# A change to a kernel

A Trainium2 kernel in Tile. Each change is traced through the code before it is run; then its result is given, and at the end why.

## The inputs

From the reference program:

~~~python
kernel_name = 'mk_decoder_preln_d2_seqx_r4_b738e9'
~~~

The reference program's inputs, by name, type and shape:

~~~text
x: float32 [8, 256, 512]
ctx_2048: float32 [8, 256, 512]
L0_attn_Wq: float32 [512, 512]
L0_attn_bq: float32 [512]
L0_attn_Wk: float32 [512, 512]
L0_attn_bk: float32 [512]
L0_attn_Wv: float32 [512, 512]
L0_attn_bv: float32 [512]
L0_attn_Wo: float32 [512, 512]
L0_attn_bo: float32 [512]
L0_xattn_ssm_kernel: float32 [32, 512]
L0_xattn_D: float32 [32]
L0_ffn_gate_w: float32 [1251, 512]
L0_ffn_gate_b: float32 [1251]
L0_ffn_vector_pool: float32 [1250, 33, 512]
L1_attn_Wq: float32 [512, 512]
L1_attn_Wk: float32 [512, 512]
L1_attn_Wv: float32 [512, 512]
L1_attn_Wo: float32 [512, 512]
L1_xattn_Wh: float32 [4, 128, 128]
L1_xattn_wg_w: float32 [512, 512]
L1_xattn_wo_w: float32 [512, 512]
L1_xattn_gn_gamma: float32 [512]
L1_xattn_gn_beta: float32 [512]
L1_ffn_Wg: float32 [512, 8]
L1_ffn_bg: float32 [8]
L1_ffn_We: float32 [512, 512]
L1_ffn_be: float32 [512]
~~~

## The kernel

This version passes the check below. Parts that the changes do not touch are left out, as marked.

~~~python
import math
from contextlib import ExitStack, contextmanager
from itertools import chain
import numpy as np
import concourse.bass as bass
import concourse.tile as tile
from concourse import mybir
from concourse.masks import make_identity
from concourse._compat import with_exitstack
F32 = mybir.dt.float32
F32R = mybir.dt.float32r
I32 = mybir.dt.int32
# ... lines 13 to 18 left out
P = 128
B, S, D = 8, 256, 512
NT = B * S // P
NC = D // P
H, HD = 16, 32
# ... lines 24 to 29 left out
RH = 4
NV, POOL_L, LAYER = 1250, 33, 16
NG = NV + 1
# ... lines 33 to 35 left out
LN_EPS, GN_EPS = 1e-5, 1e-3
MASKED = 1e30
# ... lines 38 to 43 left out
def decoder_kernel(ctx: ExitStack, tc: tile.TileContext, a: dict, out: bass.AP):
# ... lines 45 to 47 left out
    stage = ctx.enter_context(tc.tile_pool(name="stage", bufs=3))
    small = ctx.enter_context(tc.tile_pool(name="small", bufs=4))
    dram = ctx.enter_context(tc.tile_pool(name="dram", bufs=1, space=DRAM))
    def pool(stack, name, bufs=1, side="left"):
        return stack.enter_context(tc.tile_pool(name=name, bufs=bufs, side=side, reuse_waits="tile"))
    norms = pool(ctx, "norms")
    norms.tile([P, D], F32, name="xn", bufs=2)
    norms.tile([P, 2, NC, S], F32R, name="xnT", bufs=1)
    banks = {}
    @contextmanager
    def psum(pairs=0):
        with tc.tile_pool(name="psum", bufs=8 - 2 * pairs, space=PSUM, reuse_waits="tile") as banks["pool"]:
            banks["pairs"] = pairs
            yield
    def one(name):
        return banks["pool"].tile([P, 512], F32, name=name, tag="one")
# ... lines 64 to 70 left out
    def split(hi, lo, src, engine=None, pinned=False):
        high = nc.scalar.copy(hi, src)
        if pinned:
            tc.keep_in_program_order(high)
        return (engine or nc.vector).tensor_tensor(lo, src, f32(hi), ALU.subtract)
    def load_parts(dst, src, queue=None, engine=None, through=None, pinned=False):
        n = src.shape[1]
        for c in range(src.shape[0] // P):
            for k in range(0, n, D):
                m = min(D, n - k)
                st = through[c] if through else stage.tile([P, D], F32, name="stage")
                (queue or nc.sync).dma_start(out=st[:, :m], in_=src[c * P : (c + 1) * P, k : k + m])
                split(dst[:, 0, c, k : k + m], dst[:, 1, c, k : k + m], st[:, :m], engine or nc.gpsimd, pinned)
                yield
    def weight(where, name, tag=None, n=D):
        return where.tile([P, 2, NC, n], F32R, name=f"w_{name}", tag=tag or f"w_{name}")
    def load_weight(where, name, tag=None, n=D, **how):
        w = weight(where, name, tag, n)
        for _ in load_parts(w, a[name], **how):
            pass
        return w
    def load_const(name, shape, where):
        t = where.tile(shape, F32, name=f"c_{name}", tag=f"c_{name}", bufs=1)
        nc.sync.dma_start(out=t, in_=a[name])
        return t
# ... lines 96 to 99 left out
    def mm3(ps, pairs, first=True, last=True, **kw):
        n = len(pairs)
        for c, (w, v) in enumerate(pairs):
            for k, (i, j) in enumerate(((0, 1), (1, 0), (0, 0))):
                nc.tensor.matmul(
                    ps, w[i], v[j], start=first and c == 0 and k == 0, stop=last and c == n - 1 and k == 2, **kw
                )
    def parts(t, *ix):
        return [t[(slice(None), k) + ix] for k in range(2)]
    def layernorm(where, src, eps=LN_EPS, rows=P, bufs=2, pinned=False):
        stats = row_stats(src, eps, rows, pinned)
        return [normalized(where, src, stats, i, rows, bufs) for i in range(len(src))]
    def normalized(where, src, stats, i, rows=P, bufs=2):
        mv, rstd = stats
        xn = where.tile([P, D], F32, name="xn", bufs=bufs)
# ... lines 115 to 122 left out
            st = small.tile([P, 6], F32, name="st")
# ... lines 124 to 132 left out
    def transposed(xn, dst, rows=P):
        split(dst[0], dst[1], flipped(xn, rows))
    def flipped(xn, rows=P):
        ps = one("ps_tr").rearrange("p (c q) -> p c q", c=NC)
# ... lines 137 to 143 left out
    def normalized_T(where, xns, bufs):
        xnT = where.tile([P, 2, NC, S], F32R, name="xnT", tag="xnT", bufs=bufs)
        for i, xn in enumerate(xns):
            transposed(xn, parts(xnT, slice(None), slice(i * P, i * P + P)))
        return xnT
    def project_out(attT, w, b, sts=(0, 1)):
        for st in sts:
# ... lines 151 to 157 left out
        first = stage.tile([P, D], F32, name="stage")[:CH]
# ... lines 159 to 164 left out
    def attention0():
        with ExitStack() as ph:
            ph.enter_context(psum(2))
            keep = pool(ph, "a_keep", side="right")
# ... lines 169 to 175 left out
            with ExitStack() as p1:
                wk1 = pool(p1, "a_k")
# ... lines 178 to 190 left out
                wv = weight(vp, "wv0")
# ... lines 192 to 195 left out
                    st = stage.tile([P, D], F32, name="stage")
# ... lines 197 to 277 left out
            xns, xnTs, rotqs, attTs, ps_, pTs = {}, {}, {}, {}, {}, {}
# ... lines 279 to 288 left out
            def norm(b):
                xns[b] = layernorm(norms, x[2 * b : 2 * b + 2])
            def flip_x(b):
                xnTs[b] = normalized_T(norms, xns.pop(b), 1) if b else xnT0
                rotqs[b] = wkq.tile([P, 2, NC, S], F32R, name="rotq")
            def query(b, g):
                ps = one("ps_q").rearrange("p (e s) -> p e s", e=2)
                q = wkq.tile([P, 2, S], F32, name="q")
                for e in range(2):
                    ec = 2 * g + e
                    cols = slice(ec * P, (ec + 1) * P)
                    mm3(ps[:, e, :], [(parts(wq, c, cols), parts(xnTs[b], c)) for c in range(NC)])
                for e in range(2):
                    ec = 2 * g + e
# ... lines 303 to 312 left out
            def score(b, g, st):
                kbd = kbds[b % 2]
                sc = two("ps_sc")
                for e in range(2):
                    ec = 2 * g + e
                    mm3(
                        sc[:, e, : 4 * NK],
                        [(parts(rotqs[b], ec, slice(st * P, (st + 1) * P)),
                          [kbd[:, k, ec].rearrange("p r k -> p (r k)") for k in range(2)])],
                    )
                p = wk2.tile([P, 8, NK], F32, name="p", bufs=3)
                nmx = wk2.tile([P, 8], F32, name="nmx0", bufs=4)
                sm = wk2.tile([P, 8], F32, name="sm0", bufs=4)
                scv = sc[:, :, : 4 * NK].rearrange("p e (r k) -> p e r k", k=NK)
                nc.vector.tensor_reduce(nmx.rearrange("p (e r) -> p e r", e=2), scv, AX.X, ALU.max, negate=True)
                for i in range(8):
                    nc.scalar.activation(
                        p[:, i, :], scv[:, i // 4, i % 4, :], AF.Exp, bias=nmx[:, i : i + 1],
                        accum_out=sm[:, i : i + 1],
                    )
                rs = wk2.tile([P, 8], F32, name="rs0", bufs=4)
                nc.vector.reciprocal(rs, sm)
                nc.gpsimd.tensor_tensor(p, p, rs.unsqueeze(2).to_broadcast([P, 8, NK]), ALU.mult)
                ps_[b, g, st] = p
# ... lines 337 to 351 left out
            def weigh(b, g):
                for e in range(2):
                    ec = 2 * g + e
# ... lines 355 to 367 left out
            with tc.manual_schedule(engines={e.engine for e in (nc.vector, nc.scalar, nc.gpsimd)}):
# ... lines 369 to 384 left out
                wo = load_weight(keep, "wo0")
# ... lines 386 to 388 left out
            for b in range(B + 1):
                here, more = b < B, b + 1 < B
# ... lines 391 to 431 left out
    def prepare_head(h, ch, toep, kv):
# ... lines 433 to 435 left out
        for i in range(CD):
            n = CD - i
            nc.gpsimd.tensor_tensor(
                kv[:, :, first[i] : first[i] + n], ch[:, :, i:],
                ch[:, :, i : i + 1].to_broadcast([P, NC * B, n]), ALU.mult,
            )
    def prepare_first():
        room = norms.tile([P, 2 * NC * S], F32, name="prepared", tag="xnT", bufs=1)
# ... lines 444 to 450 left out
    def convolution(big, meanwhile, first_norms, prepared):
        with ExitStack() as ph:
            ph.enter_context(psum(3))
            wk2 = pool(ph, "b_work", bufs=2)
# ... lines 455 to 468 left out
            def convolve(h):
                toep, kv = made.pop(h)
# ... lines 471 to 488 left out
            def contract(h):
                qh = qf[:, :, CD * h : CD * h + CD]
                fl = fulls.pop(h).rearrange("p c b j i -> p (c b) j i")
                pr = wk2.tile([P, NC * B, CD, CD], F32, name="pr")
                nc.vector.tensor_tensor(pr, fl, qh.unsqueeze(2).to_broadcast([P, NC * B, CD, CD]), ALU.mult)
                nc.vector.tensor_reduce(qh, pr, AX.X, ALU.add)
            def flip_x(half, g):
                for i, xn in enumerate(layernorm(norms, x[4 * g + half : 4 * g + half + 3 : 2])):
                    ps = one("ps_tr").rearrange("p (c q) -> p c q", c=NC)
                    for c in range(NC):
                        nc.tensor.transpose(ps[:, c, :], xn[:, c * P : (c + 1) * P], ident)
                    nc.scalar.copy(qT[:, :, 2 * g + i, half * P : (half + 1) * P], ps)
            prepare(1)
            for g in range(B // 2 - 1):
                flip_x(0, g)
            convolve(0)
            flip_x(0, B // 2 - 1)
            convolve(1)
            for h in range(CH):
# ... lines 508 to 513 left out
                if 0 < h <= B // 2:
                    flip_x(1, h - 1)
                next(meanwhile, None)
# ... lines 517 to 521 left out
    def back(qT, t):
        b, st = t // 2, t % 2
        ps = one("ps_bk")
# ... lines 525 to 527 left out
    def nearest(gate):
        order = [*range(0, NT, 2), *range(1, NT, 2)]
        xns, xnTs, scs, reps = {}, {}, {}, {}
        def norm(k, where=norms, bufs=2):
            t, u = order[2 * k : 2 * k + 2]
            xns[t], xns[u] = layernorm(where, [x[t], x[u]], bufs=bufs)
        def flip_x(k, where=norms):
            pair = order[2 * k : 2 * k + 2]
            xnT = normalized_T(where, [xns[t] for t in pair], 1)
            for i, t in enumerate(pair):
                xnTs[t] = xnT[:, :, :, i * P : (i + 1) * P]
        def rest(qT, free_qT, next_part):
            nearest_rest(gate, order, xns, xnTs, scs, reps, norm, flip_x, qT, free_qT, next_part)
        return [lambda: norm(0), lambda: flip_x(0)], rest
# ... lines 542 to 547 stand in the diff
                sc, xnT = scs[t], xnTs[t]
                lo, hi = n * THIRD, min((n + 1) * THIRD, NGP)
                ps = one("ps_g")[:, : hi - lo]
                mm3(ps, [(parts(xnT, c), parts(gate, c, slice(lo, hi))) for c in range(NC)])
                hi = min(hi, NG)
                nc.scalar.copy(sc[:, lo:hi], ps[:, : hi - lo])
                nc.gpsimd.tensor_tensor(sc[:, lo:hi], sc[:, lo:hi], gb[:, lo:hi], ALU.add)
            def fetch(t):
                sc = scs.pop(t)
# ... lines 557 to 563 left out
                nc.vector.tensor_scalar(row, ixf, float(NV - 1), float(POOL_L), ALU.min, ALU.mult)
                rowi = wk2.tile([P, 1], U32, name="rowi", bufs=4)
                nc.vector.tensor_scalar(rowi, row, float(LAYER), None, ALU.add)
                keep = wk2.tile([P, 1], I32, name="keep", bufs=4)
                nc.vector.tensor_scalar(keep, ixf, float(NV), None, ALU.is_equal)
                rep = wk2.tile([P, D], F32, name="rep", bufs=3)
                get = nc.gpsimd.indirect_dma_start(
                    out=rep, out_offset=None, in_=a["pool"],
                    in_offset=bass.IndirectOffsetOnAxis(ap=rowi[:, 0:1], axis=0),
# ... lines 573 to 581 stand in the diff
                k = i // 2 + 1
                if k < NT // 2:
                    if i % 2:
                        flip_x(k, wk2 if k % 2 else norms)
                    else:
                        norm(k, wk2, bufs=6)
                if i >= NT - 2:
                    next(next_part, None)
                for n in range(3):
                    score(t, n)
                if i == NT - 1:
                    next(next_part, None)
                if i >= 1:
                    fetch(order[i - 1])
                if i >= 2:
                    replace(order[i - 2])
                if not i:
                    back(qT, NT - 2)
                if i in (0, 1):
                    for k in range(NT // 4):
                        back(qT, 2 * (i * NT // 4 + k) + 1)
                if i == 1:
# ... lines 604 to 610 stand in the diff
            xns, xnTs, drs, stacks, vs, attTs, weights, pTs = {}, {}, {}, {}, {}, {}, {}, {}
            def norm(b):
                xns[b] = layernorm(norms, x[2 * b : 2 * b + 2])
            def flip_x(b):
                xnTs[b] = normalized_T(norms, xns.pop(b), 1)
            def project(b, g, is_k):
                ps = one("ps_qk").rearrange("p (e s) -> p e s", e=2)
                what = "k" if is_k else "q"
                hl = wk1.tile([P, 2, 2, S], F32R, name=f"{what}hl")
                for e in range(2):
                    ec = 2 * g + e
                    cols = slice(ec * P, (ec + 1) * P)
                    w = wk if is_k else wq
                    mm3(ps[:, e, :], [(parts(w, c, cols), parts(xnTs[b], c)) for c in range(NC)])
                scales = [] if is_k else [(e, qscale[:, 2 * g + e : 2 * g + e + 1]) for e in range(2)]
                for e, sc in scales:
                    nc.scalar.activation(hl[:, 0, e], ps[:, e], AF.Copy, scale=sc)
                    nc.vector.scalar_tensor_tensor(hl[:, 1, e], ps[:, e], sc, f32(hl[:, 0, e]), ALU.mult, ALU.subtract)
                if is_k:
                    split(hl[:, 0], hl[:, 1], ps)
                dr = dram.tile([2, 4, HD, 2 * S], F32R, name=f"{what}_dr", tag=f"{what}_dr", bufs=4)
                nc.sync.dma_start(
                    out=f32(dr.rearrange("k r d x -> (r d) k x")), in_=f32(hl.rearrange("p k e s -> p k (e s)"))
                )
                drs[b, g, is_k] = dr
# ... lines 636 to 642 stand in the diff
                        out=f32(sk[HD * at : HD * at + HD].rearrange("d r e s -> d r (e s)")),
                        in_=f32(dr[k].rearrange("r d x -> d r x")),
                    )
            def value(b, tt):
                if not tt:
                    vs[b] = wk2.tile([P, 2, D], F32, name="v1")
                ps = one("ps_v1")
                mm3(ps, [(parts(xnTs[b], c, slice(tt * P, (tt + 1) * P)), parts(wv, c)) for c in range(NC)])
                nc.scalar.copy(vs[b][:, tt, :], ps)
            def score(b, ec):
                g, e = ec // 2, ec % 2
                qs, ks = stacks[b, g, False], stacks[b, g, True]
                for st in range(2):
# ... lines 656 to 664 stand in the diff
                            start=True, stop=True,
                        )
                    for r in range(4):
                        nc.vector.tensor_tensor_reduce(
                            p[:, r, :], sc[r // per][:, r % per, :], rel[:, S - nk :], slopes[4 * ec + r], BIG,
                            ALU.add, ALU.min, mn[:, r : r + 1],
                        )
                        nc.scalar.activation(
# ... lines 673 to 679 stand in the diff
                pT = pTs[b, ec] = wk2.tile([P, 4, 3, P], F32, name="pT1")
                for st, k0, place, copy in (
                    (0, 0, 0, nc.scalar.copy), (1, 0, 1, nc.scalar.copy), (1, P, 2, nc.vector.tensor_copy),
                ):
                    pst = one("ps_pt1").rearrange("p (r q) -> p r q", r=4)
                    for r in range(4):
                        nc.tensor.transpose(pst[:, r, :], weights[b, ec, st][:, r, k0 : k0 + P], ident)
                    copy(pT[:, :, place, :], pst)
            def weigh(b, ec):
                if not ec:
                    attTs[b] = wk2.tile([P, 2, NC, S], F32R, name="attT1")
                v, pT = vs[b], pTs.pop((b, ec))
                pv = one("ps_pv1")[:, :S]
                for r in range(4):
                    rows = slice(32 * r, 32 * r + 32)
                    cols = slice(ec * P + 32 * r, ec * P + 32 * r + 32)
                    nc.tensor.matmul(
                        pv[rows, :], v[:, 0, cols], pT[:, r, 0:2, :].rearrange("p i q -> p (i q)"),
                        start=True, stop=False,
                    )
# ... lines 700 to 705 stand in the diff
            norm(0)
            flip_x(0)
            yield
# ... lines 709 to 736 stand in the diff
                    project_and_stack(b, 1, True) if b else value(b, 1)
# ... lines 738 to 747 stand in the diff
                if b:
                    project_out(attTs[b - 1], wo, b - 1, (0,))
                if here:
                    flip(b, 0)
                if b:
                    project_out(attTs[b - 1], wo, b - 1, (1,))
                if not here:
                    continue
                for _ in wo_steps:
                    pass
                weigh(b, 0)
                score(b, 2)
                if more:
                    project_and_stack(b + 1, 0, False)
# ... lines 762 to 807 stand in the diff
                    for g in range(2):
                        ps = one("ps_qe").rearrange("p (e s) -> p e s", e=2)
                        for e in range(2):
# ... lines 811 to 820 stand in the diff
                            mm3(
                                scs[h // 2][:, h % 2, tt, :],
# ... lines 823 to 871 stand in the diff
                        nc.tensor.matmul(
                            ps[:, h, :], cx[:, h, tt * P : (tt + 1) * P], wh[:, h, :], start=True, stop=True
                        )
                    split(v[:, 0, tt, :, i, :], v[:, 1, tt, :, i, :], ps)
            def attend(half, st):
                o = outs[half, st] = wk2.tile([P, G4, RH, P], F32, name="o_e")
                v = vs[half]
                for h in range(RH):
                    ps = one("ps_oe")
                    mm3(
                        ps,
                        [(parts(aT, h, tt, slice(st * P, (st + 1) * P)),
                          [v[:, k, tt, h].rearrange("p b e -> p (b e)") for k in range(2)])
                         for tt in range(2)],
                    )
                    nc.scalar.copy(o[:, :, h, :], ps.rearrange("p (b e) -> p b e", e=P))
            def gated(half, st, i):
                o = outs[half, st][:, i].rearrange("p h e -> p (h e)")
                mv, rstd = row_stats([o], GN_EPS)
                yn = wk2.tile([P, D], F32, name="yn")
                centred(yn, o, mv[:, 0, 0:1])
# ... lines 893 to 899 stand in the diff
                ps = one("ps_oo")
                mm3(ps, [(parts(yT, c), parts(wow, c)) for c in range(NC)])
                t = 2 * (half * G4 + i) + st
# ... lines 903 to 908 stand in the diff
            units = [(half, st, i) for half in range(2) for st in range(2) for i in range(G4)]
            gated(*units[0])
            value(1, 1)
            gated(*units[1])
            for k, unit in enumerate(units):
                finish(*unit)
                if k < 2:
                    value(1, k + 2)
                if k == 2:
                    attend(1, 0)
                if k == 6:
                    attend(1, 1)
                    vals.close()
                    av.close()
                    fronts, rest = experts(weights, f_scope, [2 * (h * G4 + i) + st for h, st, i in units])
                if k + 2 < NT:
                    gated(*units[k + 2])
                if k >= 8:
                    next(fronts, None)
                    next(fronts, None)
        if LAST != "E":
            for _ in fronts:
                pass
            rest()
        f_scope.close()
# ... lines 934 to 940 stand in the diff
        xnTs, lts = {}, {}
        both = norms.tile([P, 2, NC, S], F32R, name="xnT", bufs=1)
        wst = cst.tile([P, NC, E], F32, name="wst")
        nc.sync.dma_start(out=wst, in_=a["wg"].rearrange("(c p) e -> p c e", p=P))
        wgt = cst.tile([P, NC, 2 * E], F32R, name="wgt")
        split(wgt[:, :, :E], wgt[:, :, E:], wst)
        be = load_row("be", D, cst)
        bg = load_row("bg", E, cst)
        before = load_const("before", [P, P], cst)
        ahead = load_const("ahead", [P, P], cst)
        lg = cst.tile([P, NT, E], F32, name="lg")
        ids = cst.tile([P, NT, E], I32, name="ids")
        nc.gpsimd.iota(ids, pattern=[[0, NT], [1, E]], base=0, channel_multiplier=0)
        idf = cst.tile([P, NT, E], F32, name="idf")
        nc.vector.tensor_copy(idf, ids)
        ones = cst.tile([P, 1], F32, name="ones")
        nc.gpsimd.memset(ones, 1.0)
        def norm(t):
            nc.sync.dma_start(out=rows[t * P : (t + 1) * P, :D], in_=x[t])
            mv, rstd = row_stats([x[t]])
            xn = norms.tile([P, D], F32, name="xn", bufs=2)
            centred(xn, x[t], mv[:, 0, 0:1])
            nc.scalar.activation(xn, xn, AF.Copy, scale=rstd[:, 0:1])
            if t in order[:2]:
                xnTs[t] = both[:, :, :, (t != order[0]) * P :][:, :, :, :P]
            else:
                xnTs[t] = cst.tile([P, 2, NC, P], F32R, name=f"xnT_f{t}")
            transposed(xn, parts(xnTs[t], slice(None)))
        def logits(t):
            ps = one("ps_lt")[: 2 * E, :P]
            hi, lo = [[xnTs[t][:, k, c] for c in range(NC)] for k in range(2)]
# ... lines 972 to 979 left out
        def by_token(t):
            back = one("ps_lg")[:, : 2 * E]
            nc.tensor.transpose(back, lts.pop(t), ident[: 2 * E, : 2 * E])
# ... lines 983 to 985 left out
        def expert(t):
            ps = one("ps_y")
            mm3(ps, [(parts(xnTs[t], c), parts(we, c)) for c in range(NC)])
            nc.vector.tensor_tensor(x[t], ps, be, ALU.add)
        def steps():
            for i in range(NT + 1):
                if i == NT - 1:
                    expert(order[0])
                if i < NT:
                    norm(order[i])
                if i >= 2:
                    logits(order[i - 2])
                if i >= 4:
                    by_token(order[i - 4])
                yield
            by_token(order[-3])
            expert(order[1])
            logits(order[-1])
            by_token(order[-2])
            by_token(order[-1])
            expert(order[2])
        def rest():
            with ExitStack() as ph:
                wk3 = pool(ph, "f_place")
                def wide(v):
                    return v.unsqueeze(2).to_broadcast([P, NT, E])
                mx = cst.tile([P, NT], F32, name="mx_f")
                nc.vector.tensor_reduce(mx, lg, AX.X, ALU.max)
                ex = cst.tile([P, NT, E], F32, name="ex_f")
                nc.vector.tensor_tensor(ex, lg, wide(mx), ALU.subtract)
                nc.scalar.activation(ex, ex, AF.Exp)
                sm = cst.tile([P, NT], F32, name="sm_f")
                nc.vector.tensor_reduce(sm, ex, AX.X, ALU.add)
                rs = cst.tile([P, NT], F32, name="rs_f")
                nc.vector.reciprocal(rs, sm)
                nc.vector.tensor_tensor(ex, ex, wide(rs), ALU.mult)
                bp = cst.tile([P, NT, 1], F32, name="bp_f")
                nc.vector.tensor_reduce(bp[:, :, 0], ex, AX.X, ALU.max)
                nc.sync.dma_start(out=rows.rearrange("(t p) d -> p t d", p=P)[:, :, D:], in_=bp)
                cand = cst.tile([P, NT, E], F32, name="cand")
                nc.vector.tensor_tensor(cand, lg, wide(mx), ALU.is_lt)
                nc.vector.scalar_tensor_tensor(cand, cand, float(E), idf, ALU.mult, ALU.add)
                best = cst.tile([P, NT], F32, name="best")
                nc.vector.tensor_reduce(best, cand, AX.X, ALU.min)
                hot = cst.tile([P, NT, E], F32, name="hot")
                nc.vector.tensor_tensor(hot, idf, wide(best), ALU.is_equal)
                hotf = hot.rearrange("p t e -> p (t e)")
                pst = one("ps_tot")[:, :1]
                nc.tensor.matmul(pst, hotf, ones, start=True, stop=True)
                totw = cst.tile([P, P], F32, name="totw")
                nc.vector.tensor_copy(totw, pst.to_broadcast([P, P]))
                psr = one("ps_rank")[:, :P]
                nc.tensor.matmul(psr, before, hotf, start=True, stop=False)
                nc.tensor.matmul(psr, totw, ahead, start=False, stop=True)
                rank = cst.tile([P, NT, E], F32, name="rank")
                nc.vector.tensor_tensor(rank, psr.rearrange("p (t e) -> p t e", e=E), hot, ALU.mult)
                place = cst.tile([P, NT], F32, name="place")
                nc.vector.tensor_reduce(place, rank, AX.X, ALU.add)
                placei = cst.tile([P, NT], U32, name="placei")
                nc.vector.tensor_copy(placei, place)
                for i, t in enumerate(order):
# ... lines 1047 to 1051 left out
                    nc.vector.scalar_tensor_tensor(met[:, :D], x[t], met[:, D:], met[:, :D], ALU.mult, ALU.add)
                    put = nc.gpsimd.indirect_dma_start(out=out, out_offset=at, in_=met[:, :D], in_offset=None)
# ... lines 1054 to 1062 left out
    with ExitStack() as qk:
        wqk = pool(qk, "d_wqk", side="right")
        wq1, wk1 = weight(wqk, "wq1"), weight(wqk, "wk1")
# ... lines 1066 to 1090 left out
def alibi_slopes():
    f = np.float32
    return f(0.5) ** (np.arange(1, H + 1, dtype=f) * f(8.0 / H))
def shape_constants():
# ... lines 1095 to 1108 left out
    decay = d.transpose(2, 0, 1).reshape(2, P, RH, S).transpose(1, 2, 0, 3).reshape(P, RH * 2 * S)
    rel = pos[None, :] - P - np.arange(P, dtype=f)[:, None]
    rel = np.where(rel <= 0, -rel, f(MASKED))
# ... lines 1112 to 1114 left out
    order = e * NT + t
# ... lines 1116 to 1121 left out
def laid_out(i):
    half = np.r_[0:HD:2, 1:HD:2]
    split = (np.arange(H)[:, None] * HD + half[None, :]).ravel()
# ... lines 1125 to 1165 left out
~~~

## The check

Each version is built for the chip and then run in the instruction-level simulator with its race detector on. The run must end, and the outputs must be finite and agree with the reference within bounds. A version can fail by a data race, a semaphore race, a deadlock, NaN or inf, wrong values, a read of memory that it has not written, or a refusal by the build. The simulator fills memory that was never written with NaN and refuses most reads of bytes that still belong to an earlier tile. Tile gives a tile its slot at its first write; tiles of one tag take their slots in the order in which the code first writes them, while other ready work may be reordered; a deadlock over slots is found when the kernel is built.

## Change 1, to the kernel above

~~~diff
--- before.py
+++ after.py
@@ -542,6 +542,8 @@
     def nearest_rest(gate, order, xns, xnTs, scs, reps, norm, flip_x, qT, free_qT, next_part):
         with ExitStack() as ph:
             wk2 = pool(ph, "c_work", bufs=2, side="right")
+            for name, n, bufs in (("rep", D, 3), ("sc_c", NG, 3), ("xn", D, 6)):
+                wk2.tile([P, n], F32, name=name, bufs=bufs)
             def score(t, n):
                 if not n:
                     scs[t] = wk2.tile([P, NG], F32, name="sc_c", bufs=3)
@@ -573,9 +575,11 @@
                 )
                 tc.keep_in_program_order(get)
                 reps[t] = rep, keep
-            def replace(t):
+            def replace(t, pinned=False):
                 rep, keep = reps.pop(t)
-                nc.vector.copy_predicated(rep, keep.to_broadcast([P, D]), xns.pop(t))
+                put = nc.vector.copy_predicated(rep, keep.to_broadcast([P, D]), xns.pop(t))
+                if pinned:
+                    tc.keep_in_program_order(put)
                 nc.vector.tensor_tensor(x[t], x[t], rep, ALU.add)
             gb = load_row("gate_b", NG, wk2)
             for i, t in enumerate(order):
@@ -604,7 +608,8 @@
                     free_qT()
             fetch(order[-1])
             replace(order[-2])
-            replace(order[-1])
+            next(next_part, None)
+            replace(order[-1], pinned=True)
     def attention1(wq, wk, free_qk, next_part):
         with ExitStack() as ph:
             wk1 = pool(ph, "d_early")
@@ -636,7 +641,7 @@
             def stack(b, g, is_k):
                 what = "k" if is_k else "q"
                 dr = drs.pop((b, g, is_k))
-                sk = (wk2 if is_k and g else wk1).tile([3 * HD, 4, 2, S], F32R, name=f"{what}_stack{g}", bufs=1)
+                sk = (wk2 if g else wk1).tile([3 * HD, 4, 2, S], F32R, name=f"{what}_stack{g}", bufs=1)
                 stacks[b, g, is_k] = sk
                 for at, k in enumerate((0, 0, 1) if is_k else (0, 1, 0)):
                     nc.sync.dma_start(
@@ -656,9 +661,9 @@
                     nk = (st + 1) * P
                     per = 4 // (st + 1)
                     sc = [one(f"ps_s{st}").rearrange("p (r k) -> p r k", k=nk) for _ in range(st + 1)]
-                    p = weights[b, ec, st] = wk2.tile([P, 4, nk], F32, name=f"p1_{st}")
-                    mn = wk2.tile([P, 4], F32, name="mn1", bufs=4)
-                    sm = wk2.tile([P, 4], F32, name="sm1", bufs=4)
+                    p = weights[b, ec, st] = wk1.tile([P, 4, nk], F32, name=f"p1_{st}", bufs=2)
+                    mn = wk1.tile([P, 4], F32, name="mn1", bufs=4)
+                    sm = wk1.tile([P, 4], F32, name="sm1", bufs=4)
                     for r in range(4):
                         nc.tensor.matmul(
                             sc[r // per][:, r % per, :], qs[:, r, e, st * P : (st + 1) * P], ks[:, r, e, :nk],
@@ -673,7 +678,7 @@
                             p[:, r, :], p[:, r, :], AF.Exp, bias=mn[:, r : r + 1], scale=-1.0,
                             accum_out=sm[:, r : r + 1],
                         )
-                    rs = wk2.tile([P, 4], F32, name="rs1", bufs=4)
+                    rs = wk1.tile([P, 4], F32, name="rs1", bufs=4)
                     nc.vector.reciprocal(rs, sm)
                     nc.gpsimd.tensor_tensor(p, p, rs.unsqueeze(2).to_broadcast([P, 4, nk]), ALU.mult)
             def flip(b, ec):
@@ -700,6 +705,8 @@
                     nc.tensor.matmul(pv[rows, P:], v[:, 1, cols], pT[:, r, 2, :], start=False, stop=True)
                 split(*parts(attTs[b], ec), pv)
             qscale = load_const("qscale", [P, NC], wk1)
+            rel = load_const("rel", [P, S], wk1)
+            slopes = [float(v) for v in alibi_slopes()]
             def project_and_stack(*args):
                 project(*args)
                 stack(*args)
@@ -709,28 +716,33 @@
             project_and_stack(0, 0, False)
             project_and_stack(0, 0, True)
             yield
-            project_and_stack(0, 1, False)
+            project(0, 1, False)
             project(0, 1, True)
+            norm(1)
             yield
+            score(0, 0)
+            score(0, 1)
+            yield
+            wop = pool(ph, "d_wo")
+            wo = weight(wop, "wo1")
             wk2 = pool(ph, "d_work", bufs=2)
             for name, shape, kind in (
-                ("attT1", [P, 2, NC, S], F32R), ("pT1", [P, 4, 3, P], F32), ("p1_0", [P, 4, P], F32),
-                ("p1_1", [P, 4, S], F32), ("v1", [P, 2, D], F32),
+                ("attT1", [P, 2, NC, S], F32R), ("pT1", [P, 4, 3, P], F32), ("v1", [P, 2, D], F32),
             ):
                 wk2.tile(shape, kind, name=name)
+            stack(0, 1, False)
             stack(0, 1, True)
-            rel = load_const("rel", [P, S], wk2)
-            slopes = [float(v) for v in alibi_slopes()]
-            wo_, wv_ = ExitStack(), ExitStack()
-            wop, wvp = pool(wo_, "d_wo"), pool(wv_, "d_wv")
-            wv, wo = load_weight(wvp, "wv1", queue=nc.scalar), weight(wop, "wo1")
+            wv_ = ExitStack()
+            wv = load_weight(pool(wv_, "d_wv"), "wv1", queue=nc.scalar, engine=nc.vector)
             wo_steps = load_parts(wo, a["wo1"], pinned=True)
-            norm(1)
             for b in range(B + 1):
                 here, more = b < B, b + 1 < B
                 if here:
-                    score(b, 0)
+                    if b:
+                        score(b, 0)
                     project_and_stack(b, 1, False) if b else value(b, 0)
+                if not here:
+                    next(next_part)
                 if b:
                     flip(b - 1, 3)
                 if here:
@@ -738,10 +750,10 @@
                 if b == B - 1:
                     wv_.close()
                     free_qk()
-                    next(next_part, None)
+                    next(next_part)
                 if b:
                     weigh(b - 1, 3)
-                if here:
+                if here and b:
                     score(b, 1)
                 if more:
                     flip_x(b + 1)
@@ -762,46 +774,70 @@
                 flip(b, 1)
                 if more:
                     project_and_stack(b + 1, 0, True)
+                else:
+                    next(next_part)
+                score(b, 3)
                 weigh(b, 1)
-                score(b, 3)
                 if more:
                     value(b + 1, 0)
                 flip(b, 2)
                 if more:
                     value(b + 1, 1)
+                else:
+                    next(next_part)
                 if b + 2 < B:
                     norm(b + 2)
                 weigh(b, 2)
-            wo_.close()
     def retention(top):
         weights = pool(top, "e_w", side="right")
         wg = load_weight(weights, "wg_w", tag="w", engine=nc.vector)
-        wow = load_weight(weights, "wo_w")
+        wow = weight(weights, "wo_w")
+        wow_steps = load_parts(wow, a["wo_w"], pinned=True)
+        av = ExitStack()
+        early = pool(av, "e_early", side="right")
+        gates = [early.tile([P, D], F32, name=f"gates{t}") for t in range(2)]
+        xns, xnTs, qTs, cTs = {}, {}, {}, {}
+        def norm(b):
+            xns[b] = layernorm(norms, x[2 * b : 2 * b + 2])
+        def gating(b, st):
+            ps = one("ps_ge")
+            mm3(ps, [(parts(xnTs[b], c, slice(st * P, (st + 1) * P)), parts(wg, c)) for c in range(NC)])
+            nc.scalar.activation(gates[2 * b + st], ps, AF.Relu)
+        norm(0)
+        whT = stage.tile([P, D], F32, name="stage").rearrange("p (h e) -> p h e", h=RH)
+        nc.sync.dma_start(out=whT, in_=a["whT"].rearrange("(h p) e -> p h e", p=P))
+        yield
+        xnTs[0] = normalized_T(norms, xns.pop(0), 1)
+        gram = early.tile([P, 2, RH, P], F32R, name="gram")
+        ps = one("ps_gr").rearrange("p (h e) -> p h e", h=RH)
+        for h in range(RH):
+            nc.tensor.matmul(ps[:, h, :], whT[:, h, :], whT[:, h, :], start=True, stop=True)
+        split(gram[:, 0], gram[:, 1], ps)
+        norm(1)
+        yield
+        gating(0, 0)
+        yield
+        gating(0, 1)
         yield
         with ExitStack() as ph:
             cst = pool(ph, "e_const")
-            av = ExitStack()
             ap_ = pool(av, "e_a", side="right")
             aT = ap_.tile([P, 2, RH, 2, S], F32R, name="aT")
             wh = cst.tile([P, RH, P], F32, name="wh")
             nc.sync.dma_start(out=wh, in_=a["wh"].rearrange("(h p) e -> p h e", p=P))
             gamma = load_row("gamma", D, cst)
             beta = load_row("beta", D, cst)
-            gates = [(ap_ if t < NT // 2 else cst).tile([P, D], F32, name=f"gates{t}") for t in range(NT)]
-            def load_ctx(where, b, **kw):
-                t = where.tile([P, RH, S], F32, name="ctx_e", **kw)
+            gates += [(ap_ if t < NT // 2 else cst).tile([P, D], F32, name=f"gates{t}") for t in range(2, NT)]
+            def load_ctx(t, b):
                 nc.sync.dma_start(out=t.rearrange("p h s -> p (h s)"), in_=a["ctxT"][:, b * RH * S : (b + 1) * RH * S])
                 return t
             with ExitStack() as p1:
                 p1.enter_context(psum(2))
                 wk2 = pool(p1, "e_work", bufs=2)
-                xns, xnTs, qTs, cTs = {}, {}, {}, {}
-                def norm(b):
-                    xns[b] = layernorm(norms, x[2 * b : 2 * b + 2])
                 def flip_x(b):
-                    xnTs[b] = normalized_T(wk2 if b % 2 else norms, xns.pop(b), 1)
+                    xnTs[b] = normalized_T(norms if b in (2, 4, B - 1) else wk2, xns.pop(b), 1)
                 def query(b):
-                    cx = load_ctx(wk2, b)
+                    cx = load_ctx(wk2.tile([P, RH, S], F32, name="ctx_e"), b)
                     cT = cTs[b] = wk2.tile([P, 2, RH, S], F32R, name="cT")
                     split(cT[:, 0], cT[:, 1], cx, nc.gpsimd)
                     qT = qTs[b] = wk2.tile([P, 2, RH, S], F32R, name="qT_e")
@@ -811,10 +847,6 @@
                             h = 2 * g + e
                             mm3(ps[:, e, :], [(parts(gram, h), parts(xnTs[b], h))])
                         split(*parts(qT, slice(2 * g, 2 * g + 2)), ps)
-                def gating(b, st):
-                    ps = one("ps_ge")
-                    mm3(ps, [(parts(xnTs[b], c, slice(st * P, (st + 1) * P)), parts(wg, c)) for c in range(NC)])
-                    nc.scalar.activation(gates[2 * b + st], ps, AF.Relu)
                 def score(b):
                     for h in range(RH):
                         for tt in range(2):
@@ -823,49 +855,52 @@
                                 [(parts(cTs[b], h, slice(tt * P, (tt + 1) * P)), parts(qTs[b], h))],
                                 first=(b == 0 and tt == 0), last=(b == B - 1), skip_group_check=True,
                             )
-                norm(0)
-                flip_x(0)
-                whT = wk2.tile([P, RH, P], F32, name="whT", bufs=1)
-                nc.sync.dma_start(out=whT, in_=a["whT"].rearrange("(h p) e -> p h e", p=P))
-                gram = wk2.tile([P, 2, RH, P], F32R, name="gram", bufs=1)
-                ps = one("ps_gr").rearrange("p (h e) -> p h e", h=RH)
-                for h in range(RH):
-                    nc.tensor.matmul(ps[:, h, :], whT[:, h, :], whT[:, h, :], start=True, stop=True)
-                split(gram[:, 0], gram[:, 1], ps)
+                flip_x(1)
                 query(0)
-                decay = wk2.tile([P, RH, 2, S], F32, name="decay", bufs=1)
-                nc.sync.dma_start(out=decay, in_=a["decay"].rearrange("p (h t s) -> p h t s", h=RH, t=2))
-                norm(1)
                 scs = [two("ps_ret").rearrange("p h (t s) -> p h t s", t=2) for _ in range(2)]
                 for b in range(B - 1):
-                    gating(b, 0)
-                    flip_x(b + 1)
-                    gating(b, 1)
+                    if b > 1:
+                        gating(b, 0)
+                    if b:
+                        flip_x(b + 1)
+                    if b > 1:
+                        gating(b, 1)
+                    if not b:
+                        gating(1, 0)
+                        gating(1, 1)
+                    next(wow_steps, None)
                     query(b + 1)
                     if b + 2 < B:
                         norm(b + 2)
                     score(b)
                 score(B - 1)
                 for h in range(RH):
-                    t = wk2.tile([P, 2, S], F32, name="a_t")
+                    decay = stage.tile([P, 2 * S], F32, name="stage")
+                    nc.sync.dma_start(out=decay, in_=a["decay"][:, h * 2 * S : (h + 1) * 2 * S])
+                    t = norms.tile([P, 2 * S], F32, name="a_t", tag="xn", bufs=2).rearrange("p (t s) -> p t s", t=2)
                     nc.scalar.activation(t, scs[h // 2][:, h % 2], AF.Abs)
-                    nc.vector.tensor_tensor(t, t, decay[:, h], ALU.mult)
+                    nc.vector.tensor_tensor(t, t, decay.rearrange("p (t s) -> p t s", t=2), ALU.mult)
                     nc.vector.tensor_scalar(t, t, 1.0, None, ALU.max)
-                    split(aT[:, 0, h], aT[:, 1, h], t, nc.gpsimd)
+                    split(aT[:, 0, h], aT[:, 1, h], t)
                 gating(B - 1, 0)
-                gating(B - 1, 1)
             f_scope = ExitStack()
             f_scope.enter_context(psum())
             vals = ExitStack()
             vp = pool(vals, "e_v", side="right")
             wk2 = pool(ph, "e_work2", bufs=2)
             G4 = B // 2
-            vs, outs, yTs = {}, {}, {}
+            vs, outs, yTs, pair = {}, {}, {}, {}
             def value(half, i):
                 if not i:
                     vs[half] = vp.tile([P, 2, 2, RH, G4, P], F32R, name="v_e")
                 v = vs[half]
-                cx = load_ctx(wk2, half * G4 + i, tag="quad", bufs=4)
+                b = half * G4 + i
+                if half and i < 2:
+                    if not i:
+                        pair[0] = norms.tile([P, 2, RH, S], F32, name="ctx_pair", tag="xnT", bufs=1)
+                    cx = load_ctx(pair[0][:, i], b)
+                else:
+                    cx = load_ctx(wk2.tile([P, RH, S], F32, name="ctx_e", tag="quad", bufs=3), b)
                 for tt in range(2):
                     ps = one("ps_ve").rearrange("p (h e) -> p h e", h=RH)
                     for h in range(RH):
@@ -893,7 +928,7 @@
                 nc.vector.scalar_tensor_tensor(yn, yn, rstd[:, 0:1], gamma, ALU.mult, ALU.mult)
                 nc.gpsimd.tensor_tensor(yn, yn, beta, ALU.add)
                 nc.gpsimd.tensor_tensor(yn, yn, gates[2 * (half * G4 + i) + st], ALU.mult)
-                yT = yTs[half, st, i] = wk2.tile([P, 2, NC, P], F32R, name="yT_e", tag="quad", bufs=4)
+                yT = yTs[half, st, i] = wk2.tile([P, 2, NC, P], F32R, name="yT_e", tag="quad", bufs=3)
                 transposed(yn, parts(yT, slice(None)))
             def finish(half, st, i):
                 yT = yTs.pop((half, st, i))
@@ -903,6 +938,8 @@
                 nc.vector.tensor_tensor(x[t], ps, x[t], ALU.add)
             for i in range(G4):
                 value(0, i)
+                if i == 2:
+                    gating(B - 1, 1)
             attend(0, 0)
             attend(0, 1)
             value(1, 0)
@@ -934,7 +971,7 @@
     def experts(weights, scope, order):
         if LAST == "E":
             return iter(()), None
-        we = load_weight(weights, "we", tag="w")
+        we = load_weight(weights, "we", tag="w", pinned=True)
         cst = pool(scope, "f_const", side="right")
         wk2 = pool(scope, "f_work", bufs=2, side="right")
         rows = dram.tile([NT * P, D + 1], F32, name="rows")
~~~

### Trace

1. The diff, hunk by hunk.
 - nearest_rest: declares `rep`, `sc_c` and `xn` in c_work; pins the last `copy_predicated`; adds a fourth `next(next_part, None)`.
 - attention1: `q_stack1` moves to `wk2`. `p1_*`, `mn1`, `sm1`, `rs1` and `rel` move to `wk1`. `norm(1)` and the first two scores come earlier. `wo` lies below d_work, `wv` is split on VectorE, and there are four strict `next(next_part)` calls.
 - retention: four early parts, an e_early pool, `wow` loaded in steps, `xnT` placement by `b in (2, 4, B - 1)`, `decay` through stage, `a_t` under norms tag `xn`, a late `gating(B-1, 1)`, `quad` with 3 buffers, and `pair` under norms tag `xnT`.
 - experts: `we` is loaded pinned.

2. Declarations in c_work. `sc_c` is [P, NG] with 3 buffers, as `score` asks. `rep` has 3 as in `fetch`, and `xn` has 6 as in `norm(k, wk2, bufs=6)`. No size or count differs, so these add no bytes.

3. Generator counts for attention1. It is resumed at i=14, twice at i=15, and once after `replace(order[-2])`: four times. Its yields follow norm/flip, the (0,0) stacks, the (0,1) projections with `norm(1)`, and `score(0,0)`, `score(0,1)`: four. No resume here reaches `pool(ph, "d_wo")`. Later resumes come from left-out driver lines.

4. Does the pinned `put` close a cycle? The pin makes it follow, at most, the VectorE work emitted before it. That includes `norm(0)`, which takes norms `xn` slots from order[12] and order[13]. Their replaces are emitted at i=14 and i=15, before `put`. `norm(1)` takes the slots of `norm(0)`, read by `flip_x(0)`. `score(0, *)` needs stacks (0,0), `rel` and `slopes`, all made in earlier parts, and nothing of tile 15. `norm(1)` reads x[2] and x[3]; x[3] is order[9], replaced at i=11. No edge runs from earlier work to `put`.

5. `p1` slots, 2 per shape. (0,0) and (0,1) fill both. `flip(0,0)` precedes `score(0,2)`, and `flip(0,1)` precedes the moved `score(0,3)`. At b=1 `score(1,0)` takes the slot of (0,2), already flipped; `flip(0,3)` comes before `score(1,2)` and `score(1,1)` takes the slot of (0,3). At b=7 `score(7,3)` still follows `flip(7,1)`. Every slot is released by work emitted earlier.

6. Stack (0,1). Both projections write their DRAM tiles before the third yield; `stack(0,1,False)` and `stack(0,1,True)` pop them after `wk2` exists. Keys (0,1,False) and (0,1,True) are both in `drs`. The `dr` tags are given `bufs=4` and have had two tiles each by then.

7. Pool nesting. The left side becomes d_early, d_wo, d_work, d_wv. `wv_.close()` at b=7 removes the top, after `value(7,*)` at b=6. On the right, `free_qk()` precedes the first retention resume. e_w and then e_early open there; e_a and e_v follow. `vals.close()` and then `av.close()` unwind e_v, then e_a and e_early.

8. Strict nexts into retention: after `free_qk()` at b=7, after `flip(7,1)`, after `flip(7,2)`, and at b=8. The yields follow whT, `norm(1)`, `gating(0,0)` and `gating(0,1)`: four against four, so no StopIteration. At the first, x[0] and x[1] have had project_out of b=0. At the second, `xnTs[0]` replaces attention1's `xnTs[7]` in the single norms slot. Its readers, project(7,0,*), project(7,1,*) and value(7,*), were emitted earlier. Local `xnTs` dictionaries differ.

9. whT. Stage [P, 512] viewed as [P, 4, 128] receives all 512 rows of `a["whT"]`. The gram matmuls in the next part read it; no `stage.tile` in the printed lines comes between. It is fp32 from SBUF into one 2 KiB bank, four regions of 128 columns, each written once and not accumulated. `start` clears the bits of earlier regions, not their data, as the Trainium skill's PSUM page states, so the values stay.

10. Space near the end of attention1: d_wv (16 KiB) is gone; e_early adds two gates of 2 KiB and gram of 2·4·128·4 = 4 KiB, 8 KiB in all. e_w was already open at that resume before. At the end of nearest, d_early gains p1 (4 + 8 KiB), rel (1 KiB) and small columns, and loses q_stack1 (8 KiB): about 5 KiB. The total cannot be formed, since the constants are left out.

11. `xnT` in retention's loop: b=0 norms, 1 wk2, 2 norms, 3 wk2, 4 norms, 5 wk2, 6 wk2, 7 norms. Tiles 5 and 6 share one wk2 slot (`bufs=1`). In iteration 5 `flip_x(6)` is emitted before `gating(5, 1)`, which still reads `xnTs[5]`. Is this a deadlock? The slot is released only after `gating(5,1)`.
 The psum(2) scope has 8 - 4 = 4 single banks. The two `ps_tr` tiles of `flip_x(6)` hold two, transposed but not evacuated. `ps_ge` of gating(5,1) takes a third, and its matmuls need only xnTs[5] and wg. Its Relu on ScalarE is unpinned and may be placed before the waiting copies. The same shape occurs with `norm(0)` in step 4, whose slot readers are emitted later. Do pins intervene? `wow_steps` has 512/128 = 4 chunks, consumed at b=0..3, so no pinned copy sits in iteration 5. The slot frees.

12. Other loop values. `flip_x(1)` runs before `query(0)`; at b=0 `gating(1, *)` reads xnTs[1]. For b=2..6 gating is in the loop, and b=7 after it, so all 16 gates are written. `flip_x(2)` at b=1 uses xns[2] from norm at b=0. Pinned wow copies at b=0..3 follow flips into slots whose readers are already emitted: xnTs[0], [1] and [2] are finished by then.

13. Abs section. `decay` slice h*512:(h+1)*512 matches the "(h t s)" layout; `a_t` is 512 columns, the size of `xn`. VectorE does the low split from SBUF, which is legal.

14. `gating(B-1, 1)` after `value(0,2)`: xnTs[7] lies in norms, which outlives `p1`, and its bank comes from the new psum(). `pair` takes tag `xnT` later, in `value(1,0)`: 2·4·256·4 = 8 KiB, equal to xnT. `both` takes it at k=8, after value(1,1) read it.

15. `quad` with 3: yT0, yT1, finish 0, ctx, yT2: live are yT1, ctx, yT2. At k=1, finish 1 frees yT1 before the next ctx, which is read at once; yT3 takes a slot that yT1 or an earlier ctx left. At most three live.

16. `we` under tag `w` waits for wg's last reader, gating(7,1), emitted long before. gates 0 to 7 go with `av.close()` at k=6; gated(units[7]), the last of half 0, ran at k=5.

17. The riskiest new access is `flip_x(6)` writing the slot that `gating(5,1)` still reads. It is closed by the slot release, the third of four banks and the end of `wow_steps` at b=3. Space at the c_work overlap stays unproved. The forecast is a pass.

Verdict before the run: it passes the check (chance of passing: 77 in 100).

### Result

The version passed the check.

## Why change 1 passed

A near version deadlocked:

~~~text
DeadlockException: Deadlock detected!
Tile stage_12239 (needed by I-12240, InstDMACopy from kernel.py::82) is waiting for a slot of tag 'stage' (without tag= or offset=, a tile's tag is its name) of pool 'stage' (bufs=3); all of that tag's slots are held by stage_12227, stage_12231, stage_12235.
Tile ctx_pair_11686 (needed by I-11687, InstDMACopy from kernel.py::823) is waiting for a slot of tag 'xnT' of pool 'norms' (bufs=1); all of that tag's slots are held by xnT_11517.
If the tiles on a line above must be live at the same time, raise bufs= for their tag or give some of them another tag.
  line 1189, in kernel: with tile.TileContext(nc) as tc:
~~~

From that version to this one (the hunks that bear on the fault; 12 others are left out):

~~~diff
--- before.py
+++ after.py
@@ -869,9 +876,12 @@
                 score(B - 1)
                 for h in range(RH):
-                    t = wk2.tile([P, 2, S], F32, name="a_t")
+                    decay = stage.tile([P, 2 * S], F32, name="stage")
+                    nc.sync.dma_start(out=decay, in_=a["decay"][:, h * 2 * S : (h + 1) * 2 * S])
+                    t = norms.tile([P, 2 * S], F32, name="a_t", tag="xn", bufs=2).rearrange("p (t s) -> p t s", t=2)
                     nc.scalar.activation(t, scs[h // 2][:, h % 2], AF.Abs)
-                    nc.vector.tensor_tensor(t, t, decay[:, h], ALU.mult)
+                    nc.vector.tensor_tensor(t, t, decay.rearrange("p (t s) -> p t s", t=2), ALU.mult)
                     nc.vector.tensor_scalar(t, t, 1.0, None, ALU.max)
-                    split(aT[:, 0, h], aT[:, 1, h], t, nc.gpsimd)
+                    split(aT[:, 0, h], aT[:, 1, h], t)
+                gating(B - 1, 0)
             f_scope = ExitStack()
             f_scope.enter_context(psum())
@@ -886,8 +896,8 @@
                 v = vs[half]
                 b = half * G4 + i
-                if i >= 2:
-                    if i == 2:
+                if half and i < 2:
+                    if not i:
                         pair[0] = norms.tile([P, 2, RH, S], F32, name="ctx_pair", tag="xnT", bufs=1)
-                    cx = load_ctx(pair[0][:, i - 2], b)
+                    cx = load_ctx(pair[0][:, i], b)
                 else:
                     cx = load_ctx(wk2.tile([P, RH, S], F32, name="ctx_e", tag="quad", bufs=3), b)
@@ -929,6 +939,6 @@
             for i in range(G4):
                 value(0, i)
-                if i >= 2:
-                    gating(B - 1, i - 2)
+                if i == 2:
+                    gating(B - 1, 1)
             attend(0, 0)
             attend(0, 1)
~~~

The closest hazard is the single `xnT` slot of `norms`. After the retention loop it holds `xnTs[B - 1]`, read last by `gating(B - 1, 0)` and `gating(B - 1, 1)`. In the near version `value(0, 2)` took that slot for `ctx_pair`, while both gatings came after `value(0, 2)`, under `if i >= 2`. Banks of tag `one` are first written in code order, so `ps_ge` had to follow the `ps_ve` tiles of `value(0, 2)`. These need `ctx_pair`, which waits for the slot that only the gatings release. The message names this wait: `ctx_pair_11686`, held by `xnT_11517`. The stage line is likely a consequence. The stage tiles held are likely pieces of `we`, whose tag `w` waits for `wg`, read last by the same gatings. The message does not name that link.

The passing version emits `gating(B - 1, 0)` before `f_scope` and `gating(B - 1, 1)` after `value(0, 2)`, whose context is now a `quad` tile. `pair` is taken only under `if half and i < 2`, in `value(1, 0)`, after every reader of `xnTs[B - 1]`. The deciding rules are the stated first-write order of a tag and the slot wait in the message.

On a chip. No chip run of this version is shown, and a pass in the simulator leaves that open.

The trace in hindsight. Step 14 decided it, but thinly: it puts `pair` "later, in `value(1,0)`" without saying that the slot's last reader must be emitted first because `ps_ge` queues behind `ps_ve` in tag `one`. Step 4 is false where it says that `norm(0)` takes `norms` slots of `xn` from order[12] and order[13]: in `nearest_rest` every `norm(k, wk2, bufs=6)` writes `c_work`, so those slots were held by the tiles of order[0] and order[1], replaced at i=2 and i=3. The sentence of step 11 that gives `norm(0)` as the same shape, with slot readers emitted later, is false for the same reason. Neither changes the forecast, since the true readers are emitted even earlier. Step 17 ranked `flip_x(6)` against `gating(5,1)` as riskiest; the printed hunks do not show whether that pair stands in the near version, and its message does not name it. The account of that pair holds: the two `ps_tr` tiles need only `xn`, and `ps_ge` is the third of four banks. The pass settles the space that step 10 could not total because lines are left out, and the pinned `put` of step 4.

To carry over. When a change gives a one-buffer tag to a new tile, check that every reader of the old tile is emitted before the new tile's first dependent write in any other shared tag, PSUM banks included.
